# A change to a kernel

A Trainium2 kernel in Tile. Each change is traced through the code before it is run; then its result is given, and at the end why.

## The kernel

This version passes the check below.

~~~python
from contextlib import ExitStack
import concourse.bass as bass
import concourse.tile as tile
from concourse import mybir
from concourse._compat import with_exitstack
from concourse.masks import make_identity
F32 = mybir.dt.float32
I32 = mybir.dt.int32
AF = mybir.ActivationFunctionType
ALU = mybir.AluOpType
P = 128
OH = 512
CG = 2
OQ = 256
SCALING = 2.0
@with_exitstack
def kernel_body(
    ctx: ExitStack,
    tc: tile.TileContext,
    xT: bass.AP,
    coeff: bass.AP,
    itok: bass.AP,
    mask: bass.AP,
    w0T: bass.AP,
    b0: bass.AP,
    w1T: bass.AP,
    b1: bass.AP,
    lora_a: bass.AP,
    lora_b: bass.AP,
    outT: bass.AP,
):
    nc = tc.nc
    B, NG, _, _, T = xT.shape
    R = lora_b.shape[1]
    SLOTS = lora_b.shape[0]
    D = lora_b.shape[2]
    NC = D // P
    TPH = OH // P
    GB = 4
    NGROUP = B // GB
    S = 32
    const = ctx.enter_context(tc.tile_pool(name="const", bufs=1))
    mpool = ctx.enter_context(tc.tile_pool(name="mask", bufs=3))
    wpool = ctx.enter_context(tc.tile_pool(name="weff", bufs=3))
    xpool = ctx.enter_context(tc.tile_pool(name="x", bufs=2))
    ypool = ctx.enter_context(tc.tile_pool(name="y", bufs=1))
    tpool = ctx.enter_context(tc.tile_pool(name="T", bufs=6))
    spool = ctx.enter_context(tc.tile_pool(name="t", bufs=8))
    lpool = ctx.enter_context(tc.tile_pool(name="leaf", bufs=7))
    qpool = ctx.enter_context(tc.tile_pool(name="q", bufs=16))
    bpool = ctx.enter_context(tc.tile_pool(name="lb", bufs=1))
    dram = ctx.enter_context(tc.tile_pool(name="dram", bufs=1, space=bass.MemoryType.DRAM))
    psum = ctx.enter_context(tc.tile_pool(name="ps", bufs=8, space=bass.MemoryType.PSUM))
    coeff_bc = const.tile([P, B], F32, tag="coeff", name="coeff_bc")
    nc.scalar.dma_start(coeff_bc, coeff.to_broadcast([P, B]))
    itok_sb = const.tile([1, B], I32, tag="itok", name="itok_sb")
    nc.gpsimd.dma_start(itok_sb, itok)
    b0_sb = const.tile([P, NC], F32, tag="b0", name="b0_sb")
    nc.gpsimd.dma_start(b0_sb, b0)
    two_c = const.tile([P, B], F32, tag="two_c", name="two_c")
    nc.vector.tensor_scalar_mul(two_c, coeff_bc, 2.0)
    neg_c = const.tile([P, B], F32, tag="neg_c", name="neg_c")
    nc.vector.tensor_scalar_mul(neg_c, coeff_bc, -1.0)
    ONE = R
    lb_pad = const.tile([P, D], F32, tag="lb", name="lb_pad")
    nc.gpsimd.memset(lb_pad, 0.0)
    nc.gpsimd.dma_start(lb_pad[ONE : ONE + 1, :], b1)
    h_one, h_diff = [], []
    for i in range(GB):
        t = const.tile([P, T], F32, tag=f"h{i}", name=f"h_{i}")
        nc.gpsimd.memset(t, 0.0)
        h_one.append(t)
    ones = const.tile([1, T], F32, tag="ones", name="ones")
    nc.gpsimd.memset(ones, 1.0)
    for i in range(GB):
        nc.gpsimd.dma_start(h_one[i][ONE : ONE + 1, :], ones)
    for i in range(2):
        t = const.tile([P, T], F32, tag=f"hd{i}", name=f"hd_{i}")
        nc.gpsimd.memset(t, 0.0)
        h_diff.append(t)
    ident = const.tile([P, P], F32, tag="ident", name="ident")
    make_identity(nc, ident)
    x_sb, m_sb, weff, w0_sb, raw = {}, {}, {}, {}, {}
    pieces = [(b, h, g) for b in range(B) for h in range(2) for g in range(NG)]
    def quad(name):
        return qpool.tile([P, CG, OQ], F32, tag="q", name=name)
    def load(k: int):
        b, h, g = pieces[k]
        m_sb[k] = mpool.tile([P, CG, OH], I32, tag="m", name=f"m_{k}")
        nc.sync.dma_start(m_sb[k], mask[b, h, g])
        if b == 0:
            w0_sb[h, g] = const.tile([P, CG, OH], F32, tag=f"w0{h}{g}", name=f"w0_{h}_{g}")
            nc.sync.dma_start(w0_sb[h, g], w0T[h, g])
        if h == 0:
            x_sb[b, g] = xpool.tile([P, CG, T], F32, tag=f"x{g}", name=f"x_{b}_{g}")
            nc.sync.dma_start(x_sb[b, g], xT[b, g])
        if b == 1:
            n = h * NG + g
            for q, r in ((n // 2, 2 * (n % 2)), (n // 2, 2 * (n % 2) + 1)):
                raw[q, r] = quad(f"w1_{q}_{r}")
                nc.sync.dma_start(raw[q, r], w1T[q, r])
    def build(k: int):
        b, h, g = pieces[k]
        w = wpool.tile([P, CG, OH], F32, tag="w", name=f"w_{k}")
        nc.scalar.activation(
            w, m_sb.pop(k), AF.Identity, bias=neg_c[:, b : b + 1], scale=two_c[:, b : b + 1]
        )
        nc.vector.tensor_add(w, w, w0_sb[h, g])
        weff[k] = w
    LOADS_AHEAD = 4
    BUILDS_AHEAD = 2
    n_pieces = len(pieces)
    def bank(name):
        return psum.tile([P, 2, T], F32, tag="ps", name=name)
    def first_layer(b: int, h: int, y, beside):
        ps = [bank(f"ps1_{b}_{h}_{i}") for i in range(TPH // 2)]
        for g in range(NG):
            k = (b * 2 + h) * NG + g
            if k + LOADS_AHEAD < n_pieces:
                load(k + LOADS_AHEAD)
            if k + BUILDS_AHEAD < n_pieces:
                build(k + BUILDS_AHEAD)
            w = weff.pop(k)
            for c in range(CG):
                for j in range(TPH):
                    first = g == 0 and c == 0
                    nc.tensor.matmul(
                        ps[j // 2][:, j % 2, :],
                        lhsT=w[:, c, j * P : (j + 1) * P],
                        rhs=x_sb[b, g][:, c, :],
                        start=first and j % 2 == 0,
                        stop=g == NG - 1 and c == CG - 1,
                        skip_group_check=True,
                    )
            beside()
        for j in range(TPH):
            ot = h * TPH + j
            nc.vector.scalar_tensor_tensor(
                y[:, j, :],
                ps[j // 2][:, j % 2, :],
                b0_sb[:, ot : ot + 1],
                x_sb[b, ot // CG][:, ot % CG, :],
                ALU.add,
                ALU.add,
            )
    leaf_at = {}
    def keep(outer, inner, t):
        leaf_at[outer, inner] = dram.tile(
            [P, CG, OQ], F32, tag=f"{outer}{inner}", name=f"leaf_{outer}_{inner}"
        )
        nc.gpsimd.dma_start(leaf_at[outer, inner], t)
    def combine_weights():
        quads = {
            f"A{i + 1}{j + 1}": {
                (u, v): raw[2 * i + u, 2 * j + v] for u in range(2) for v in range(2)
            }
            for i in range(2)
            for j in range(2)
        }
        for q in range(NG):
            for c in range(CG):
                d = raw[q, q][:, c, c * P : (c + 1) * P]
                nc.vector.tensor_add(d, d, ident)
                yield
        def inner(name, blocks, own):
            a11, a12, a21, a22 = (blocks[u, v] for u in range(2) for v in range(2))
            s = {}
            for n in ("s1", "s2", "s3", "s4"):
                s[n] = lpool.tile([P, CG, OQ], F32, tag="l", name=f"{name}_{n}")
                if n == "s1":
                    nc.vector.tensor_add(s[n], a21, a22)
                elif n == "s2":
                    nc.vector.tensor_sub(s[n], s["s1"], a11)
                elif n == "s3":
                    nc.vector.tensor_sub(s[n], a11, a21)
                else:
                    nc.vector.tensor_sub(s[n], a12, s["s2"])
                keep(name, n, s[n])
                yield
            for n, t in (("a11", a11), ("a12", a12), ("a22", a22)):
                if n in own:
                    keep(name, n, t)
        def outer(name, op, x, y):
            tiles = [tpool.tile([P, 2, CG, OQ], F32, tag="T", name=f"{name}_{u}") for u in range(2)]
            out = {(u, v): tiles[u][:, v] for u in range(2) for v in range(2)}
            for uv in out:
                op(out[uv], x[uv], y[uv])
                yield
            quads[name] = out
        for i, j, name in ((0, 0, "A11"), (0, 1, "A12"), (1, 1, "A22")):
            for n, (u, v) in (("a11", (0, 0)), ("a12", (0, 1)), ("a22", (1, 1))):
                leaf_at[name, n] = w1T[2 * i + u, 2 * j + v]
        every = ("a11", "a12", "a22")
        yield from inner("A11", quads["A11"], ("a11", "a22"))
        yield from inner("A12", quads["A12"], ())
        yield from inner("A22", quads["A22"], ("a11", "a22"))
        yield from outer("S1", nc.vector.tensor_add, quads["A21"], quads["A22"])
        yield from inner("S1", quads["S1"], every)
        yield from outer("S2", nc.vector.tensor_sub, quads["S1"], quads["A11"])
        yield from inner("S2", quads["S2"], every)
        yield from outer("S4", nc.vector.tensor_sub, quads["A12"], quads["S2"])
        yield from inner("S4", quads["S4"], every)
        yield from outer("S3", nc.vector.tensor_sub, quads["A11"], quads["A21"])
        yield from inner("S3", quads["S3"], every)
    la_of = {}
    def load_adapters(group: int):
        a = bpool.tile([P, GB, NC, R], F32, tag="la", name=f"la_{group}")
        for i in range(GB):
            b = GB * group + i
            slot = nc.gpsimd.value_load(itok_sb[0:1, b : b + 1], min_val=0, max_val=SLOTS - 1)
            nc.gpsimd.dma_start(
                a[:, i].rearrange("p c r -> p (c r)"),
                lora_a[bass.ds(slot, 1)].rearrange("s p f -> (s p) f"),
            )
            nc.gpsimd.dma_start(
                lb_pad[i * S : i * S + R, :],
                lora_b[bass.ds(slot, 1)].rearrange("s r o -> (s r) o"),
            )
        bd = bpool.tile([P, 2, OQ], F32, tag="lbd", name=f"lbd_{group}")
        for i in range(2):
            lo = lb_pad[:, i * OH : i * OH + OQ]
            nc.gpsimd.tensor_sub(bd[:, i, :], lo, lb_pad[:, i * OH + OQ : (i + 1) * OH])
        la_of[group] = a, bd
    class Right:
        def __init__(self, name, tiles):
            self.name = name
            self.b = {(u, v): tiles[v][:, 2 * u : 2 * u + 2, :] for u in range(2) for v in range(2)}
            self.t = {}
        def sums(self):
            b, t = self.b, self.t
            for n in ("t1", "t2", "t3", "t4"):
                t[n] = spool.tile([P, CG, T], F32, tag="t", name=f"{self.name}_{n}")
                if n == "t1":
                    nc.vector.tensor_sub(t[n], b[0, 1], b[0, 0])
                elif n == "t2":
                    nc.vector.tensor_sub(t[n], b[1, 1], t["t1"])
                elif n == "t3":
                    nc.vector.tensor_sub(t[n], b[1, 1], b[0, 1])
                else:
                    nc.vector.tensor_sub(t[n], b[1, 0], t["t2"])
                yield
    def second_layer(group: int, y, first, second):
        a, bd = la_of[group]
        halves = [[[y[2 * j + v][i] for v in range(2)] for j in range(2)] for i in range(2)]
        (b11, b12), (b21, b22) = halves
        left_leaf, right = {}, {}
        def load_leaves(name):
            for n in ("a11", "s1", "s2", "a12", "s3", "a22", "s4"):
                t = lpool.tile([P, CG, OQ], F32, tag="l", name=f"l{group}_{name}_{n}")
                nc.sync.dma_start(t, leaf_at[name, n])
                left_leaf[name, n] = t
        def big(name, x, y):
            tiles = []
            for v in range(2):
                t = tpool.tile([P, TPH, T], F32, tag="T", name=f"{name}_{group}_{v}")
                nc.vector.tensor_sub(t, x[v], y[v])
                tiles.append(t)
            return tiles
        def product(ps, l, r, first=False):
            for c in range(CG):
                for j in range(2):
                    nc.tensor.matmul(
                        ps[:, j, :],
                        lhsT=l[:, c, j * P : (j + 1) * P],
                        rhs=r[:, c, :],
                        start=first and c == 0 and j == 0,
                        stop=False,
                        skip_group_check=True,
                    )
        def up(ps, cols, h):
            for j in range(2):
                nc.tensor.matmul(
                    ps[:, j, :],
                    lhsT=cols[:, j * P : (j + 1) * P],
                    rhs=h,
                    start=False,
                    stop=True,
                    skip_group_check=True,
                )
        def down():
            ph = bank(f"psh_{group}")
            for c in range(NC):
                for i in range(GB):
                    nc.tensor.matmul(
                        ph[i * S : i * S + R, 0, :],
                        lhsT=a[:, i, c, :],
                        rhs=y[i][c // TPH][:, c % TPH, :],
                        start=(c == 0),
                        stop=(c == NC - 1),
                    )
            for i in range(GB):
                rows = slice(i * S, i * S + R)
                nc.scalar.mul(h_one[i][rows, :], ph[rows, 0, :], SCALING)
                nc.scalar.mul(
                    h_diff[i % 2][rows, :], ph[rows, 0, :], SCALING if i < 2 else -SCALING
                )
        banks = {}
        def begin(n, name, r):
            banks[n] = bank(f"X_{group}_{n}")
            product(banks[n], left_leaf[name, "a11"], r.b[0, 0], first=True)
        def read(out, ps, other=None):
            if other is None:
                nc.scalar.copy(out, ps)
            else:
                nc.vector.tensor_add(out, ps, other)
        def store(o, i, j, u, v):
            nc.gpsimd.dma_start(outT[GB * group + 2 * j + v, 2 * i + u], o)
        UV = [(0, 0), (0, 1), (1, 1), (1, 0)]
        def run(n, name, r, seed, out, adapters, nxt, dest, beside):
            leaf = {k: left_leaf.pop((name, k)) for k in ("a11", "s1", "s2", "a12", "s3", "a22", "s4")}
            other = seed or {uv: None for uv in UV}
            X = banks.pop(n)
            if adapters:
                i, h = adapters
                lo = lb_pad[:, i * OH : i * OH + OQ]
                hi = lb_pad[:, i * OH + OQ : (i + 1) * OH]
            read(out[0, 0], X, other[0, 0])
            Z = bank(f"Z_{group}_{n}")
            product(Z, leaf["s1"], r.t["t1"], first=True)
            if adapters:
                up(Z, hi, h[1])
            product(X, leaf["s2"], r.t["t2"])
            next(beside, None)
            read(out[0, 1], X, other[0, 1])
            Y = bank(f"Y_{group}_{n}")
            product(Y, leaf["a12"], r.b[1, 0], first=True)
            if adapters:
                up(Y, lo, h[0])
            read(out[0, 0], Y, out[0, 0])
            if dest:
                store(out[0, 0], *dest, 0, 0)
            product(X, leaf["s3"], r.t["t3"])
            next(beside, None)
            read(out[1, 1], X, other[1, 1])
            read(out[1, 1], Z, out[1, 1])
            if dest:
                store(out[1, 1], *dest, 1, 1)
            nxt()
            next(beside, None)
            product(X, leaf["a22"], r.t["t4"])
            if adapters:
                up(X, hi, h[0])
            read(out[1, 0], X, other[1, 0])
            if dest:
                store(out[1, 0], *dest, 1, 0)
            next(beside, None)
            product(Z, leaf["s4"], r.b[1, 1])
            if adapters:
                up(Z, bd[:, i, :], h[1])
            read(out[0, 1], Z, out[0, 1])
            if dest:
                store(out[0, 1], *dest, 0, 1)
            for _ in beside:
                pass
        def quads(name):
            return {(u, v): quad(f"{name}{u}{v}_{group}") for u, v in UV}
        h_lo, h_hi = h_one[:2], h_one[2:]
        plan = ["A11", "A12", "S1", "S2", "S4", "S3", "A22"]
        r = {"A11": first, "A12": second, "S4": Right(f"b22_{group}", b22)}
        def make_right(name, tiles):
            r[name] = Right(f"{name}_{group}", tiles)
            return r[name]
        def follow(n):
            def go():
                if n == 1:
                    down()
                if n < len(plan):
                    load_leaves(plan[n])
                    begin(n, plan[n], r[plan[n]])
            return go
        big_t = {}
        def beside_1():
            big_t[1] = big("T1", b12, b11)
            yield
            yield
            yield from make_right("S1", big_t[1]).sums()
        def beside_2():
            big_t[2] = big("T2", b22, big_t[1])
            yield
            yield
            yield from make_right("S2", big_t[2]).sums()
        def beside_3():
            yield from r["S4"].sums()
        def beside_4():
            big_t[3] = big("T3", b22, b12)
            yield
            yield from make_right("S3", big_t[3]).sums()
        def beside_5():
            big_t[4] = big("T4", b21, big_t[2])
            yield
            yield from make_right("A22", big_t[4]).sums()
        load_leaves("A11")
        begin(0, "A11", first)
        none = iter(())
        e1 = quads("e1")
        run(0, "A11", first, None, e1, None, follow(1), None, beside_1())
        c11 = quads("c11")
        run(1, "A12", second, e1, c11, (0, h_lo), follow(2), (0, 0), beside_2())
        e5 = quads("e5")
        run(2, "S1", r["S1"], None, e5, None, follow(3), None, beside_3())
        run(3, "S2", r["S2"], e1, e1, None, follow(4), None, beside_4())
        c12 = quads("c12")
        for uv in UV:
            nc.vector.tensor_add(c12[uv], e1[uv], e5[uv])
        run(4, "S4", r["S4"], c12, c12, (0, h_hi), follow(5), (0, 1), beside_5())
        run(5, "S3", r["S3"], e1, e1, (1, h_hi), follow(6), None, none)
        for u, v in UV:
            nc.vector.tensor_add(e5[u, v], e1[u, v], e5[u, v])
            store(e5[u, v], 1, 1, u, v)
        run(6, "A22", r["A22"], e1, e1, (1, h_diff), follow(7), (1, 0), none)
    for k in range(LOADS_AHEAD):
        load(k)
    for k in range(BUILDS_AHEAD):
        build(k)
    sums = iter(())
    def step():
        for _ in range(3):
            next(sums, None)
    for group in range(NGROUP):
        load_adapters(group)
        y = [
            [
                ypool.tile([P, TPH, T], F32, tag=f"y{i}{h}", name=f"y_{GB * group + i}_{h}")
                for h in range(2)
            ]
            for i in range(GB)
        ]
        first = Right(f"b11_{group}", [y[0][0], y[1][0]])
        second = Right(f"b21_{group}", [y[0][1], y[1][1]])
        for i in range(GB):
            for h in range(2):
                if i == 1 and h == 1 and group == 0:
                    sums = combine_weights()
                if i == 3:
                    for _ in (first, second)[h].sums():
                        pass
                first_layer(GB * group + i, h, y[i][h], step)
        for _ in sums:
            pass
        second_layer(group, y, first, second)
def kernel(
    x,
    condB_coeff,
    itok_B_0_23,
    mask_Bx4096x4096_ik1,
    L0_cond_W,
    L0_cond_b,
    L1_cond_W,
    L1_cond_b,
    L1_cond_lora_As,
    L1_cond_lora_Bs,
):
    import concourse.bacc as bacc
    import numpy as np
    from concourse.bass_utils import run_bass_kernel_spmd
    def laid(a):
        return np.ascontiguousarray(a)
    x = np.asarray(x)
    B, T, D = x.shape
    NG = D // (CG * P)
    def pieces(a):
        lead = a.shape[:-2]
        n = len(lead)
        a = a.reshape(*lead, NG, CG, P, D // OH, OH)
        return laid(a.transpose(*range(n), n + 3, n, n + 2, n + 1, n + 4))
    As = np.asarray(L1_cond_lora_As)
    slots, _, R = As.shape
    arrays = {
        "xT": laid(x.transpose(0, 2, 1).reshape(B, NG, CG, P, T).transpose(0, 1, 3, 2, 4)),
        "coeff": laid(np.asarray(condB_coeff).reshape(1, B)),
        "itok": laid(np.asarray(itok_B_0_23).reshape(1, B)),
        "mask": pieces(np.asarray(mask_Bx4096x4096_ik1)),
        "w0T": pieces(np.asarray(L0_cond_W).T),
        "b0": laid(np.asarray(L0_cond_b).reshape(D // P, P).T),
        "w1T": laid(
            np.asarray(L1_cond_W).reshape(NG, OQ, NG, CG, P).transpose(0, 2, 4, 3, 1)
        ),
        "b1": laid(np.asarray(L1_cond_b).reshape(1, D)),
        "lora_a": laid(
            As.reshape(slots, D // P, P, R).transpose(0, 2, 1, 3).reshape(slots, P, (D // P) * R)
        ),
        "lora_b": laid(np.asarray(L1_cond_lora_Bs)),
    }
    nc = bacc.Bacc("TRN2", target_bir_lowering=False, num_devices=1)
    args = [
        nc.dram_tensor(name, a.shape, mybir.dt.from_np(a.dtype), kind="ExternalInput").ap()
        for name, a in arrays.items()
    ]
    outT = nc.dram_tensor("outT", (B, NG, P, CG, T), F32, kind="ExternalOutput").ap()
    with tile.TileContext(nc) as tc:
        kernel_body(tc, *args, outT)
    r = run_bass_kernel_spmd(nc, [arrays], core_ids=[0])
    outT = np.asarray(r.results[0]["outT"]).transpose(0, 1, 3, 2, 4).reshape(B, D, T)
    return laid(outT.transpose(0, 2, 1))
~~~

## The check

Each version is built for the chip and then run in the instruction-level simulator with its race detector on. The run must end, and the outputs must be finite and agree with the reference within bounds. A version can fail by a data race, a semaphore race, a deadlock, NaN or inf, wrong values, a read of memory that it has not written, or a refusal by the build. The simulator fills memory that was never written with NaN and refuses most reads of bytes that still belong to an earlier tile. Tile gives a tile its slot at its first write; tiles of one tag take their slots in the order in which the code first writes them, while other ready work may be reordered; a deadlock over slots is found when the kernel is built.

## Change 1, to the kernel above

~~~diff
--- before.py
+++ after.py
@@ -47,7 +47,7 @@
     tpool = ctx.enter_context(tc.tile_pool(name="T", bufs=6))
     spool = ctx.enter_context(tc.tile_pool(name="t", bufs=8))
     lpool = ctx.enter_context(tc.tile_pool(name="leaf", bufs=7))
-    qpool = ctx.enter_context(tc.tile_pool(name="q", bufs=16))
+    qpool = ctx.enter_context(tc.tile_pool(name="q", bufs=20))
     bpool = ctx.enter_context(tc.tile_pool(name="lb", bufs=1))
     dram = ctx.enter_context(tc.tile_pool(name="dram", bufs=1, space=bass.MemoryType.DRAM))
     psum = ctx.enter_context(tc.tile_pool(name="ps", bufs=8, space=bass.MemoryType.PSUM))
@@ -61,23 +61,16 @@
     nc.vector.tensor_scalar_mul(two_c, coeff_bc, 2.0)
     neg_c = const.tile([P, B], F32, tag="neg_c", name="neg_c")
     nc.vector.tensor_scalar_mul(neg_c, coeff_bc, -1.0)
-    ONE = R
     lb_pad = const.tile([P, D], F32, tag="lb", name="lb_pad")
     nc.gpsimd.memset(lb_pad, 0.0)
-    nc.gpsimd.dma_start(lb_pad[ONE : ONE + 1, :], b1)
-    h_one, h_diff = [], []
-    for i in range(GB):
-        t = const.tile([P, T], F32, tag=f"h{i}", name=f"h_{i}")
-        nc.gpsimd.memset(t, 0.0)
-        h_one.append(t)
+    h_sb = const.tile([P, T], F32, tag="h", name="h_sb")
+    nc.gpsimd.memset(h_sb, 0.0)
     ones = const.tile([1, T], F32, tag="ones", name="ones")
     nc.gpsimd.memset(ones, 1.0)
     for i in range(GB):
-        nc.gpsimd.dma_start(h_one[i][ONE : ONE + 1, :], ones)
-    for i in range(2):
-        t = const.tile([P, T], F32, tag=f"hd{i}", name=f"hd_{i}")
-        nc.gpsimd.memset(t, 0.0)
-        h_diff.append(t)
+        one = slice(i * S + R, i * S + R + 1)
+        nc.gpsimd.dma_start(lb_pad[one, :], b1)
+        nc.gpsimd.dma_start(h_sb[one, :], ones)
     ident = const.tile([P, P], F32, tag="ident", name="ident")
     make_identity(nc, ident)
     x_sb, m_sb, weff, w0_sb, raw = {}, {}, {}, {}, {}
@@ -216,11 +209,7 @@
                 lb_pad[i * S : i * S + R, :],
                 lora_b[bass.ds(slot, 1)].rearrange("s r o -> (s r) o"),
             )
-        bd = bpool.tile([P, 2, OQ], F32, tag="lbd", name=f"lbd_{group}")
-        for i in range(2):
-            lo = lb_pad[:, i * OH : i * OH + OQ]
-            nc.gpsimd.tensor_sub(bd[:, i, :], lo, lb_pad[:, i * OH + OQ : (i + 1) * OH])
-        la_of[group] = a, bd
+        la_of[group] = a
     class Right:
         def __init__(self, name, tiles):
             self.name = name
@@ -240,7 +229,7 @@
                     nc.vector.tensor_sub(t[n], b[1, 0], t["t2"])
                 yield
     def second_layer(group: int, y, first, second):
-        a, bd = la_of[group]
+        a = la_of[group]
         halves = [[[y[2 * j + v][i] for v in range(2)] for j in range(2)] for i in range(2)]
         (b11, b12), (b21, b22) = halves
         left_leaf, right = {}, {}
@@ -267,16 +256,22 @@
                         stop=False,
                         skip_group_check=True,
                     )
-        def up(ps, cols, h):
+        def up(i, u, dest):
+            ps = [bank(f"G{b}_{group}_{i}{u}") for b in range(GB)]
             for j in range(2):
-                nc.tensor.matmul(
-                    ps[:, j, :],
-                    lhsT=cols[:, j * P : (j + 1) * P],
-                    rhs=h,
-                    start=False,
-                    stop=True,
-                    skip_group_check=True,
-                )
+                o = (2 * i + u) * OQ + j * P
+                for b in range(GB):
+                    rows = slice(b * S, (b + 1) * S)
+                    nc.tensor.matmul(
+                        ps[b][:, j, :],
+                        lhsT=lb_pad[rows, o : o + P],
+                        rhs=h_sb[rows, :],
+                        start=j == 0,
+                        stop=j == 1,
+                        skip_group_check=True,
+                    )
+            for b in range(GB):
+                nc.scalar.copy(dest[b // 2][u, b % 2], ps[b])
         def down():
             ph = bank(f"psh_{group}")
             for c in range(NC):
@@ -290,10 +285,7 @@
                     )
             for i in range(GB):
                 rows = slice(i * S, i * S + R)
-                nc.scalar.mul(h_one[i][rows, :], ph[rows, 0, :], SCALING)
-                nc.scalar.mul(
-                    h_diff[i % 2][rows, :], ph[rows, 0, :], SCALING if i < 2 else -SCALING
-                )
+                nc.scalar.mul(h_sb[rows, :], ph[rows, 0, :], SCALING)
         banks = {}
         def begin(n, name, r):
             banks[n] = bank(f"X_{group}_{n}")
@@ -306,108 +298,102 @@
         def store(o, i, j, u, v):
             nc.gpsimd.dma_start(outT[GB * group + 2 * j + v, 2 * i + u], o)
         UV = [(0, 0), (0, 1), (1, 1), (1, 0)]
-        def run(n, name, r, seed, out, adapters, nxt, dest, beside):
+        def run(n, name, r, seed, out, dest=None, beside=None, early=None, mid=None, late=None, then=None):
             leaf = {k: left_leaf.pop((name, k)) for k in ("a11", "s1", "s2", "a12", "s3", "a22", "s4")}
             other = seed or {uv: None for uv in UV}
+            beside = beside or iter(())
             X = banks.pop(n)
-            if adapters:
-                i, h = adapters
-                lo = lb_pad[:, i * OH : i * OH + OQ]
-                hi = lb_pad[:, i * OH + OQ : (i + 1) * OH]
+            def done(uv):
+                if dest:
+                    store(out[uv], *dest, *uv)
+                if then:
+                    then(uv)
             read(out[0, 0], X, other[0, 0])
             Z = bank(f"Z_{group}_{n}")
             product(Z, leaf["s1"], r.t["t1"], first=True)
-            if adapters:
-                up(Z, hi, h[1])
+            if early:
+                early()
             product(X, leaf["s2"], r.t["t2"])
             next(beside, None)
             read(out[0, 1], X, other[0, 1])
             Y = bank(f"Y_{group}_{n}")
             product(Y, leaf["a12"], r.b[1, 0], first=True)
-            if adapters:
-                up(Y, lo, h[0])
             read(out[0, 0], Y, out[0, 0])
-            if dest:
-                store(out[0, 0], *dest, 0, 0)
+            done((0, 0))
+            if mid:
+                mid()
             product(X, leaf["s3"], r.t["t3"])
             next(beside, None)
             read(out[1, 1], X, other[1, 1])
             read(out[1, 1], Z, out[1, 1])
-            if dest:
-                store(out[1, 1], *dest, 1, 1)
-            nxt()
+            done((1, 1))
+            if n + 1 < len(plan):
+                load_leaves(plan[n + 1])
+                begin(n + 1, plan[n + 1], right[plan[n + 1]])
             next(beside, None)
             product(X, leaf["a22"], r.t["t4"])
-            if adapters:
-                up(X, hi, h[0])
             read(out[1, 0], X, other[1, 0])
-            if dest:
-                store(out[1, 0], *dest, 1, 0)
+            done((1, 0))
             next(beside, None)
+            if late:
+                late()
             product(Z, leaf["s4"], r.b[1, 1])
-            if adapters:
-                up(Z, bd[:, i, :], h[1])
             read(out[0, 1], Z, out[0, 1])
-            if dest:
-                store(out[0, 1], *dest, 0, 1)
+            done((0, 1))
             for _ in beside:
                 pass
         def quads(name):
             return {(u, v): quad(f"{name}{u}{v}_{group}") for u, v in UV}
-        h_lo, h_hi = h_one[:2], h_one[2:]
+        def add(o, x):
+            nc.vector.tensor_add(o, o, x)
         plan = ["A11", "A12", "S1", "S2", "S4", "S3", "A22"]
-        r = {"A11": first, "A12": second, "S4": Right(f"b22_{group}", b22)}
-        def make_right(name, tiles):
-            r[name] = Right(f"{name}_{group}", tiles)
-            return r[name]
-        def follow(n):
-            def go():
-                if n == 1:
-                    down()
-                if n < len(plan):
-                    load_leaves(plan[n])
-                    begin(n, plan[n], r[plan[n]])
-            return go
+        right.update({"A11": first, "A12": second, "S4": Right(f"b22_{group}", b22)})
         big_t = {}
-        def beside_1():
-            big_t[1] = big("T1", b12, b11)
+        def outer_sum(n, x, y, left):
+            big_t[n] = big(f"T{n}", x, y)
+            right[left] = Right(f"T{n}_{group}", big_t[n])
             yield
             yield
-            yield from make_right("S1", big_t[1]).sums()
-        def beside_2():
-            big_t[2] = big("T2", b22, big_t[1])
-            yield
-            yield
-            yield from make_right("S2", big_t[2]).sums()
-        def beside_3():
-            yield from r["S4"].sums()
-        def beside_4():
-            big_t[3] = big("T3", b22, b12)
-            yield
-            yield from make_right("S3", big_t[3]).sums()
-        def beside_5():
-            big_t[4] = big("T4", b21, big_t[2])
-            yield
-            yield from make_right("A22", big_t[4]).sums()
+            yield from right[left].sums()
+        def inner_sums(left):
+            yield from right[left].sums()
         load_leaves("A11")
         begin(0, "A11", first)
-        none = iter(())
-        e1 = quads("e1")
-        run(0, "A11", first, None, e1, None, follow(1), None, beside_1())
-        c11 = quads("c11")
-        run(1, "A12", second, e1, c11, (0, h_lo), follow(2), (0, 0), beside_2())
+        e1, c11, c12 = quads("e1"), quads("c11"), quads("c12")
+        lower = (c11, c12)
+        run(
+            0, "A11", first, None, e1,
+            beside=outer_sum(1, b12, b11, "S1"),
+            early=down,
+            mid=lambda: up(0, 0, lower),
+            late=lambda: up(0, 1, lower),
+            then=lambda uv: add(c11[uv], e1[uv]),
+        )
+        run(1, "A12", second, c11, c11, dest=(0, 0), beside=outer_sum(2, b22, big_t[1], "S2"))
         e5 = quads("e5")
-        run(2, "S1", r["S1"], None, e5, None, follow(3), None, beside_3())
-        run(3, "S2", r["S2"], e1, e1, None, follow(4), None, beside_4())
-        c12 = quads("c12")
-        for uv in UV:
-            nc.vector.tensor_add(c12[uv], e1[uv], e5[uv])
-        run(4, "S4", r["S4"], c12, c12, (0, h_hi), follow(5), (0, 1), beside_5())
-        run(5, "S3", r["S3"], e1, e1, (1, h_hi), follow(6), None, none)
-        for u, v in UV:
-            nc.vector.tensor_add(e5[u, v], e1[u, v], e5[u, v])
-            store(e5[u, v], 1, 1, u, v)
-        run(6, "A22", r["A22"], e1, e1, (1, h_diff), follow(7), (1, 0), none)
+        run(2, "S1", right["S1"], None, e5, beside=inner_sums("S4"), then=lambda uv: add(c12[uv], e5[uv]))
+        run(
+            3, "S2", right["S2"], e1, e1,
+            beside=outer_sum(3, b22, b12, "S3"),
+            then=lambda uv: add(c12[uv], e1[uv]),
+        )
+        c21, c22 = quads("c21"), quads("c22")
+        upper = (c21, c22)
+        run(
+            4, "S4", right["S4"], c12, c12,
+            dest=(0, 1),
+            beside=outer_sum(4, b21, big_t[2], "A22"),
+            mid=lambda: up(1, 0, upper),
+            late=lambda: up(1, 1, upper),
+        )
+        run(5, "S3", right["S3"], e1, e1, then=lambda uv: add(c21[uv], e1[uv]))
+        def last_quarter():
+            for u, v in UV:
+                add(c22[u, v], e5[u, v])
+                add(c22[u, v], e1[u, v])
+                store(c22[u, v], 1, 1, u, v)
+                yield
+        run(6, "A22", right["A22"], c21, c21, dest=(1, 0), beside=last_quarter())
     for k in range(LOADS_AHEAD):
         load(k)
     for k in range(BUILDS_AHEAD):
~~~

### Trace

1. The diff, hunk by hunk.
 - `qpool` bufs 16 → 20 (tag "q").
 - Six h tiles become one `h_sb`. The bias row `b1` and the ones row go in at `i*S+R` for each of the 4 samples.
 - `bd` (tag "lbd") is removed, and `la_of` holds only `a`.
 - `up` becomes `up(i, u, dest)`: 4 new PSUM banks `G{b}`, 32-row matmuls, and four `nc.scalar.copy` into `dest[b // 2][u, b % 2]`.
 - `down` writes `h_sb` only.
 - `run` loses its adapters and gains `early`, `mid`, `late`, `then` and an inner `done(uv)`.
 - The plan calls are rewritten: c11, c12, c21 and c22 become running accumulators through `add(o, x)`.

2. Space. `ps` is [P, 2, T] in a bank and is read into a [P, CG, OQ] quad, so T = 256. Two 512-wide halves give D = 1024, NC = 8, NG = 4. Per partition, in KiB: `q` grows by 4 × 2 = 8; the h tiles shrink from 6 × 1 to 1, so −5; `lbd` is −2. Net growth is +1.
 The total: const is w0 8 × 4 = 32, lb 4, h 1, ones 1, ident 0.5, so 38.5. Then mask 12, weff 12, x 4 × 2 × 2 = 16, y 8 × 4 = 32, T 24, t 16, leaf 14, q 40, which add 166. The sum is 204.5 KiB = 209,408 bytes, plus `la` at 4·8·R·4 = 128R bytes, plus a few small const tiles. The Trainium skill's SBUF page gives about 208 KiB usable, which leaves about 3,400 bytes. R = 16 takes 2,048 of them. R is not printed, so the sum is probable, not proved.

3. `h_sb` and `lb_pad`. Are all 32 rows of each sample written before `up` reads them? `nc.gpsimd.memset(h_sb, 0.0)` covers the tile, `nc.gpsimd.dma_start(h_sb[one, :], ones)` sets row 32i+R, and `nc.scalar.mul(h_sb[rows, :], ph[rows, 0, :], SCALING)` sets the R rows. `lb_pad` is likewise zeroed, then given `b1` and the adapter rows. With K = 32 at base 0, 32, 64 or 96, each product yields one sample's adapter plus its bias. `early=down` runs before `mid`, so the h rows come from this group. Closed by the memset lines.

4. The matmuls of `up`. Bank b receives only row tile b, so different row tiles use different banks. That matters, because the PSUM page warns that two row tiles may not write one bank at the same time. For j = 0, `start=j == 0` clears the bank's bits; for j = 1 there is no start, the bits of its 256 columns are clear, and it overwrites. Width 256 ≤ 512. The values are right.

5. PSUM slots. Eight banks exist. At `mid` of run 0, X and Z are live, Y is read out, psh is drained by the scalar muls, and G0..G3 need four. At `late`, X, Z and the next X are live plus four G, which is seven. Each G is freed by its own copy. No cycle is seen.

6. Who writes c11 before the first add? Run 0 passes `then=lambda uv: add(c11[uv], e1[uv])`, and `add` is `nc.vector.tensor_add(o, o, x)`, so it reads c11[uv]. The only other writer of c11 in run 0 is `nc.scalar.copy(dest[b // 2][u, b % 2], ps[b])` with `lower = (c11, c12)`. `mid` is `up(0, 0, lower)` and fills, over b = 0..3, c11[0,0], c11[0,1], c12[0,0], c12[0,1]. `late` is `up(0, 1, lower)` and fills c11[1,0], c11[1,1], c12[1,0], c12[1,1].

7. Run 0 in code order:
 - `read(out[0, 0], X, ...)` writes e1[0,0]; then `early()`.
 - `read(out[0, 1], X, ...)` writes e1[0,1].
 - `read(out[0, 0], Y, out[0, 0])` completes e1[0,0].
 - `done((0, 0))` calls `then`, which is `tensor_add(c11[0,0], c11[0,0], e1[0,0])`.
 - Only afterwards comes `if mid: mid()`.
 So the add on c11[0,0] is traced before any write of c11[0,0].

8. Could something have filled c11[0,0] earlier? `e1, c11, c12 = quads("e1"), quads("c11"), quads("c12")` only calls `tile()`; there is no memset or copy. The slot comes with the first write, and that first write is the add itself. Could the scheduler move the copy before the add? The traced order makes the copy a later overwrite of bytes that the add reads and writes, so dependency tracking keeps it after. The question does not close: this is a read of unwritten bytes.

9. The remaining adds of run 0. `done((1, 1))` and `done((1, 0))` both come before `if late: late()`, so c11[1,1] and c11[1,0] are also read first. Only `done((0, 1))` finds its c11 tile filled by `mid`. Three of four adds read nothing valid.

10. What lies in those bytes? The raw w1 quads take 16 slots; e1[0,0] and e1[0,1] are first written before c11[0,0]. Its slot is either a fresh one, holding NaN, or a freed raw slot, holding bytes of an earlier tile. Both are reads that the check rejects. Afterwards the copies replace c11[0,0], c11[1,1] and c11[1,0], so e1 is lost there; had the run survived, the result would be wrong values.

11. The upper half. c21 and c22 are written by `mid` and `late` of run 4, and their adds sit in run 5 and in `last_quarter`, later in the code. c12 gets its adds in runs 2 and 3, after run 0's `late`. These are sound, so only run 0 combines fill and add in one run.

12. Slots of "q" and names. Live at most: e1, c11, c12, e5 (16), then c21 and c22 once c11 is stored by run 1, so 20. `right` is filled before each `begin`: "A12" by `right.update`, "S1" by the first `next(beside, None)` of run 0. `big_t[1]` exists when run 1 is called. No deadlock is seen.

13. Weighing. The space sum is close but likely fits. The first certain fault, on every schedule, is the add on c11[0,0] at `done((0, 0))` in run 0, ahead of `mid()`; the adds on (1,1) and (1,0) repeat it. The forecast is a read of memory never written, or still another tile's, with a NaN on the way and wrong values as its lesser forms.

Verdict before the run: it reads memory that it has not written, or goes out of bounds (chance of passing: 3 in 100).

### Result

The version read memory that it had not written, or went out of bounds.

~~~text
RuntimeError: Attempt to read data for sbuf tensor c1100_0_953 (id: 193) accessed memory that's uninitialized
~~~

## Trying a fix

Steps 6 to 9 found this fault: `c1100_0_953` in the message is the quad `c11[0, 0]` of group 0, read by its `add`. The adds must follow both `up` fills; a loop after run 0 provides that, as `e1` stays unchanged until run 3.

~~~diff
--- before.py
+++ after.py
@@ -368,6 +368,7 @@
             mid=lambda: up(0, 0, lower),
             late=lambda: up(0, 1, lower),
-            then=lambda uv: add(c11[uv], e1[uv]),
         )
+        for uv in UV:
+            add(c11[uv], e1[uv])
         run(1, "A12", second, c11, c11, dest=(0, 0), beside=outer_sum(2, b22, big_t[1], "S2"))
         e5 = quads("e5")
~~~

All four `c11` quads are now filled by `mid` and `late` before any add reads them, and run 1 takes the sums as its seed. The "q" tiles stay at 20 live, and no pool grows. The remaining risk is what the first fault hid: the 32-row matmuls of `up`, its bank turnover, and the later accumulation into `c12`, `c21` and `c22`. The order of those fills and adds holds in the code. Chance of passing: 88 in 100.

The patched version passed the check.

The pass confirms that the fills now precede the adds, and that nothing else in the change fails the check; the patched version was not run on a chip. The patch cures the fault. It gives up adding each block as run 0 finishes it. "must follow both `up` fills" is too strong: `c11[0, 0]` and `c11[0, 1]` need only `mid`. Calling both fills before `done((0, 0))` would likely serve too, untested.

## Why change 1 failed

The deciding rule comes from the code: an in-place add needs its destination filled first. The passing kernel passed e1 to run 1 as the seed and never added into an empty c11.

A chip would be harmed, by the code (not run): the later copies overwrite three of the four sums, so e1 is missing from those stored c11 blocks.

The trace in hindsight. The forecast was right. Step 7 decided it, and steps 6 and 8 excluded another writer; all three hold. Step 5 counts one bank too many at `late`: the last read of X, into out[1, 0], already stands before `late()` in the code, so Z, the next X and four G make six, and its conclusion holds.

Recounted: 204.5 KiB is 209,408 bytes, leaving about 3,400 of about 212,800. The 20 live quads of step 12, repeated with the fix, count whole sets. In code order run 1 has stored all of c11 before e5 is first written, so those two sets do not overlap. Run 4 has stored three of the four c12 quads before `late`, so the peak there is e1, e5, c21, c22 and one quad of c12, which is 17. That fits the 20 slots, so the conclusion of step 12 holds.

Step 2 rested on R, which is not printed. The first result settles that the failing version was built, with no refusal over space or slots, and the patched version passed too, as steps 2, 5 and 12 expected. Of the two contents in step 10, the message says uninitialized. The lost e1 in step 10, a second effect of the same early adds, is gone from the patched version, where every add follows its fill.

To carry over. When a callback adds in place into a tile that another callback of the same routine fills, list the call order inside that routine for each index and check that the fill precedes each add.
